# A change to a kernel

A Trainium2 kernel in raw Bass. Each change is traced through the code before it is run; then its result is given, and at the end why.

## The inputs

The reference program's inputs, by name, type and shape:

~~~text
L0_attn_x: float32 [8, 512, 256]
L0_attn_w_dq: float32 [192, 256]
L0_attn_w_uq: float32 [256, 192]
L0_attn_w_dkv: float32 [64, 256]
L0_attn_w_uk: float32 [256, 64]
L0_attn_w_uv: float32 [256, 64]
L0_attn_w_qr: float32 [1024, 192]
L0_attn_w_kr: float32 [1024, 256]
L0_attn_w_out: float32 [256, 256]
L0_ffn_gate_weight: float32 [32, 256]
L0_ffn_gate_up_proj: float32 [32, 192, 256]
L0_ffn_down_proj: float32 [32, 256, 96]
L0_ffn_merge_groups: int32 [32]
L0_ffn_dominant_experts: int32 [8]
L0_c: float32 [8, 256]
L0_wmod: float32 [256, 1536]
~~~

## The kernel

This version passes the check below. Parts that the changes do not touch are left out, as marked.

~~~python
from contextlib import ExitStack
import numpy as np
import concourse.bass as bass
from concourse import mybir
ALU = mybir.AluOpType
ACT = mybir.ActivationFunctionType
AX_X = mybir.AxisListType.X
F32 = mybir.dt.float32
F32R = mybir.dt.float32r
BF16 = mybir.dt.bfloat16
I32 = mybir.dt.int32
P = 128
B, S, E = 8, 512, 256
H, HD, RD = 16, 16, 64
HALF = RD // 2
CQ, CKV = 192, 64
HG = 4
NG = H // HG
DK = RD + HD
TT = S // P
EC = E // P
SCALE = float(1.0 / np.sqrt(DK))
EPS = 1e-5
NX, TOPK, G, FI = 32, 8, 8, 96
FT = G * FI // P
NROPE = 2 * P
NQ = NG * NROPE + H * HD
MASKED = -1.0e30
ST_TILES = []
for _q0 in range(0, S, 2 * P):
    for _j in range(_q0 // P + 2):
        _from = max(_q0, _j * P)
        ST_TILES.append((_j, _from, _q0 + 2 * P - _from, _j * P >= _q0))
NTILE = len(ST_TILES)
PT_COLS = HG * 2 * P
PT_RING = 2
ST_JOBS = [(u, h, min(HG, 512 // t[2])) for u, t in enumerate(ST_TILES) for h in range(0, HG, min(HG, 512 // t[2]))]
NST = len(ST_JOBS)
MAX_JOBS = []
for _h in (0, 2):
    MAX_JOBS += [[(_h, 3)], [(_h, 0), (_h, 2)], [(_h + 1, 3)], [(_h + 1, 0), (_h + 1, 2)], [(_h, 1), (_h + 1, 1)]]
NMAX = len(MAX_JOBS)
MAX_FROM = 2
FULL_RING, PROB_RING, OT_BANKS = 4, 2, 2
INNER_RING = 4
HV = HD + 1
FUSE = [(c, at, min(512, NQ - at)) for c in range(EC) for at in range(0, NQ, 512)]
def project_steps(ahead, g, between=()):
    out = [("rope", ahead, g, 0), ("rotate", ahead, g, 0), *between, ("rope", ahead, g, 1), ("rotate", ahead, g, 1)]
    return out + ([("content", ahead, g)] if g % 2 == 0 else [])
def attend_steps(g, maxima, between={}):
    out, at = [], 0
    for n in range(NST):
        out.append(("score", 0, g, n))
        u = ST_JOBS[n][0]
        if u > 0 and (n + 1 == NST or ST_JOBS[n + 1][0] > u):
            out.append(("value", 0, g, u - 1))
        if n >= MAX_FROM:
            take = len(maxima) * (n - MAX_FROM + 1) // (NST - 1 - MAX_FROM)
            out += maxima[at:take]
            at = take
        out += between.get(n, [])
    return out + [("value", 0, g, NTILE - 1)]
def all_maxima(ahead, g):
    return [("maxima", ahead, g, i) for i in range(NMAX)]
def setup_steps():
    out = [("stats1", 0)] + [("fuse", i) for i in range(len(FUSE))]
    out += [("silu",), ("mod",), ("gates",), ("norm1", 0), ("split_keys",), ("turn1", 0, 0), ("turn1", 0, 1)]
    out += [("latent", 0)] + project_steps(0, 0) + [("heads", 0, 0), ("values", 0, 0), ("values", 0, 1)]
    out += project_steps(0, 1) + [("heads", 0, 1)] + all_maxima(0, 0)
    return out + [("spread",), ("split_ffn",)] + project_steps(0, 2, [("shift", 0, 0)])
def body_steps(last):
    def next_batch(*steps):
        return [] if last else list(steps)
    out = [("loads", 0)] + next_batch(("load_next", 1))
    out += attend_steps(0, all_maxima(0, 1), {6: next_batch(("stats1", 1))})
    out += [("shift", 0, 1), ("heads", 0, 2)] + project_steps(0, 3) + [("attn_out", 0, 0)]
    out += attend_steps(1, all_maxima(0, 2), {4: next_batch(("norm1", 1)),
                                              8: next_batch(("turn1", 1, 0), ("turn1", 1, 1))})
    out += [("shift", 0, 2), ("heads", 0, 3), ("attn_out", 0, 1)]
    out += next_batch(("latent", 1), *project_steps(1, 0))
    out += attend_steps(2, all_maxima(0, 3)) + [("shift", 0, 3)] + next_batch(("heads", 1, 0))
    out += next_batch(*project_steps(1, 1)) + [("attn_out", 0, 2)]
    out += attend_steps(3, next_batch(*all_maxima(1, 0))) + next_batch(("shift", 1, 0), ("heads", 1, 1))
    out += [("attn_out", 0, 3)]
    out += next_batch(("values", 1, 0), ("values", 1, 1), ("rope", 1, 2, 0), ("rotate", 1, 2, 0))
    out += [("mix", 0, 0), ("mix", 0, 1), ("stats2", 0), ("norm2", 0)]
    out += next_batch(("content", 1, 2)) + [("turn2", 0, 0), ("turn2", 0, 1)]
    out += next_batch(("rope", 1, 2, 1), ("rotate", 1, 2, 1))
    out += [("logits", 0, 0), ("logits", 0, 1), ("top", 0)]
    out += [("gate", 0, 0), ("up", 0, 0), ("gate", 0, 1), ("up", 0, 1), ("turn_w", 0), ("gate", 0, 2), ("up", 0, 2)]
    for k in range(3, FT):
        out += [("weigh", 0, k - 3), ("gate", 0, k), ("up", 0, k), ("down", 0, k - 3)]
    for k in range(FT - 3, FT):
        out.append(("weigh", 0, k))
    return out + [("down", 0, k) for k in range(FT - 3, FT)] + [("join", 0, 0), ("join", 0, 1), ("store", 0)]
def banks_of(step):
    kind = step[0]
    if kind in ("rope", "content"):
        return 2
    return int(kind in ("mod", "gates", "turn1", "turn2", "fuse", "latent", "values", "maxima", "shift",
                        "logits", "gate", "up", "turn_w", "weigh"))
def ring_places(steps):
    place, n = {}, 0
    for s in steps:
        for i in range(banks_of(s)):
            place[(*s, i) if banks_of(s) > 1 else s] = n
            n += 1
    return place, n
SETUP, FIRST, LAST = setup_steps(), body_steps(False), body_steps(True)
PLACES = {}
for _name, _steps in (("setup", SETUP), ("body", FIRST), ("last", LAST)):
    PLACES[_name] = ring_places(_steps)
NSETUP, NBODY = PLACES["setup"][1], PLACES["body"][1]
assert NBODY % FULL_RING == 0
class Count:
    def __init__(self, sem, per, by=1):
        self.sem, self.per, self.by = sem, per, by
    def at(self, b, ahead, k):
        return b * (self.per * self.by) + (ahead * self.per + k + 1) * self.by
def block_program(nc, x, wu_t, w_dq, wk_t, wdkv_t, wuk_t, wuv_t, wo_p, gw_t, gup_t, dn_t, groups, chosen,
                  c_t, wmod, cos_t, sin_t, out):
    gates_dram = nc.dram_tensor("gates_scratch", [B, 2 * E], F32, kind="Internal").ap()
    ctx = ExitStack()
    with ctx:
        def sb(name, shape, dt=F32):
            return ctx.enter_context(nc.sbuf_tensor(name, shape, dt))
        def sem(name):
            return ctx.enter_context(nc.semaphore(name))
        wq_hi, wq_lo = sb("wq_hi", [P, EC, NQ], F32R), sb("wq_lo", [P, EC, NQ], F32R)
        wk_hi, wk_lo = sb("wk_hi", [P, EC, NG * NROPE], F32R), sb("wk_lo", [P, EC, NG * NROPE], F32R)
        wd_hi, wd_lo = sb("wd_hi", [P, EC, CKV], F32R), sb("wd_lo", [P, EC, CKV], F32R)
        gu_hi, gu_lo = sb("gu_hi", [P, EC, 2 * G * FI], F32R), sb("gu_lo", [P, EC, 2 * G * FI], F32R)
        gw_hi, gw_lo = sb("gw_hi", [P, EC, NX], F32R), sb("gw_lo", [P, EC, NX], F32R)
        wuk, wuv = sb("wuk", [CKV, E]), sb("wuv", [CKV, E])
        wo = sb("wo", [P, NG, E])
        dn = sb("dn", [P, FT, E])
        spread = sb("spread", [2 * NX, G * FI], F32R)
        table = sb("table", [P, 2, S])
        modT = sb("modT", [P, 8, B])
# ... lines 141 to 150 left out
        h2_hi, h2_lo = sb("h2_hi", [P, EC, S], F32R), sb("h2_lo", [P, EC, S], F32R)
        rot = sb("rot", [P, 2, 2, 4, S])
        con = sb("con", [P, 2, 2, S])
        qh = sb("qh", [P, 2, HG, S], F32R)
        kh = sb("kh", [P, 2, HG, S], F32R)
        pt = sb("pt", [P, PT_RING * PT_COLS])
        inner = pt[:, :].rearrange("p (k s) -> p k s", k=INNER_RING)
        on = sb("on", [P, NG, S])
        small = sb("small", [P, 128])
        sum2 = hf[:, 0, :].rearrange("p (t e) -> p t e", t=2)
        wT = sb("wT", [2 * NX, S], F32R)
        mcol = sb("mcol", [P, 2, HG * TT])
        nm = sb("nm", [HG * TT, 2, P])
        stat, mv = small[:, 0:24].rearrange("p (t k) -> p t k", t=TT), small[:, 24:32].rearrange("p (t k) -> p t k", t=TT)
        veps, rstd = small[:, 32:36], small[:, 36:40]
        lg = sb("lg", [P, TT, NX])
        ex = sb("ex", [P, TT, NX])
        rest = sb("rest", [P, TT, NX])
        top8 = small[:, 40:72].rearrange("p (t k) -> p t k", t=TT)
        mx, den, rden = small[:, 72:76], small[:, 76:80], small[:, 80:84]
        scT = sb("scT", [P, EC, B])
        ct = sb("ct", [P, EC, B])
        gid = small[0:2 * NX, 100:101]
        idx_sb = sb("idx_sb", [1, G], I32)
        grp_i = sb("grp_i", [2 * NX, 1], I32)
        gclamp = rot[0:B, 1, 1, 2:4, :]
        def flat(tile, dims="p a b s"):
            return tile.rearrange(f"{dims} -> {dims[0]} ({dims[2:]})")
        gu_st = [room[:, 0:2 * G * FI] for room in (pt[:, :], flat(on[:, :, :], "p g s"))]
        wk_st = [flat(xr[:, :, :], "p t e"), flat(con[:, :, :, :])[:, 0:NG * NROPE]]
        gnum = flat(con[:, :, :, :])[:, NG * NROPE:NG * NROPE + G * FI]
        rot_flat, at = flat(rot[:, :, :, :, :], "p a b k s"), [0]
        def staged(chunks, n):
            at[0] += chunks * n
            return rot_flat[:, at[0] - chunks * n:at[0]].rearrange("p (c n) -> p c n", c=chunks)
        wu_st, wdq_st, wd_st, gw_st = staged(2, NQ), staged(2, E), staged(EC, CKV), staged(EC, NX)
        wmod_st = staged(EC, 6 * E)
        assert at[0] <= (2 * 2 * 4 - 2) * S
        full = [ctx.enter_context(nc.psum_tensor(f"full{i}", [P, 512], F32)) for i in range(FULL_RING)]
        prob = [ctx.enter_context(nc.psum_tensor(f"prob{i}", [P, 512], F32)) for i in range(PROB_RING)]
        ot = [ctx.enter_context(nc.psum_tensor(f"ot{i}", [P, 512], F32)) for i in range(OT_BANKS)]
        ld_x, ld_mod, ld_q, ld_k, ld_tab, ld_small, ld_ffn, ld_idx = (
            sem(n) for n in ("ld_x", "ld_mod", "ld_q", "ld_k", "ld_tab", "ld_small", "ld_ffn", "ld_idx"))
        x_loaded = Count(sem("x_loaded"), 1, 16)
        res_loaded = Count(sem("res_loaded"), 1, 16)
        gate_loaded = Count(sem("gate_loaded"), 1, 16)
        gates_stored = sem("gates_stored")
        stored = Count(sem("stored"), 1, 16)
        NHD = 6
        heads_loaded = [Count(sem(f"heads_loaded{i}"), NG // 2, 16 * NHD) for i in range(2)]
        shift_loaded = [Count(sem(f"shift_loaded{i}"), NG // 2, 16) for i in range(2)]
        full_sem, prob_sem = sem("full_filled"), sem("prob_filled")
        prob_filled = Count(prob_sem, NG * NST)
        value_added = Count(sem("value_added"), NG * NTILE)
        mix_filled = Count(sem("mix_filled"), 2)
        down_done = Count(sem("down_done"), FT)
# ... lines 207 to 235 left out
        silu_ready, mod_read, mod_ready, gates_read = (sem(n) for n in ("silu_ready", "mod_read", "mod_ready", "gates_read"))
        gates_ready, spread_ready, fuse_read, ffn_split = (
            sem(n) for n in ("gates_ready", "spread_ready", "fuse_read", "ffn_split"))
        waits_passed = sem("waits_passed")
        setup_chain = sem("setup_chain")
# ... lines 241 to 246 left out
        con_ready = Count(sem("con_ready"), NG)
# ... lines 248 to 254 left out
        def full_value(b, part, place):
            if part == "setup":
                return place + 1
            return b * NBODY + (NSETUP + place + 1)
        def bank(part, place):
            return full[(place if part == "setup" else NSETUP + place) % FULL_RING]
        def wait_full(e, b, part, step):
            place = PLACES[part][0][step]
            e.wait_ge(full_sem, full_value(b, part, place))
            return bank(part, place)
        def wait(e, count, b, ahead, k):
            v = count.at(b, ahead, k)
            if not isinstance(v, int) or v > 0:
                e.wait_ge(count.sem, v)
        def wait_alone(e, count, b, ahead, k):
            wait(e, count, b, ahead, k)
            e.sem_inc(waits_passed, 1)
        def reader(step):
            kind, ahead = step[0], step[1] if len(step) > 1 else 0
            return {
                "turn1": lambda: (turned[0], ahead, step[2]),
                "turn2": lambda: (turned[1], ahead, step[2]),
                "latent": lambda: (latent_ready, ahead, 0),
                "values": lambda: (vals_ready, ahead, step[2]),
                "rope": lambda: (rotated, ahead, 2 * step[2] + step[3]),
                "content": lambda: (con_ready, ahead, step[2] + step[3]),
                "maxima": lambda: (max_read, ahead, NMAX * step[2] + step[3]),
                "shift": lambda: (nm_ready, ahead, step[2]),
                "logits": lambda: (logits_read, ahead, step[2]),
                "gate": lambda: (gate_used, ahead, step[2]),
# ... lines 285 to 288 left out
        ORDER = {part: sorted(PLACES[part][0], key=PLACES[part][0].get) for part in PLACES}
        SETUP_READ = {("mod",): (mod_read, 1), ("gates",): (gates_read, 1),
                      **{("fuse", i): (fuse_read, i + 1) for i in range(len(FUSE))}}
        def take_bank(e, b, part, step):
            place = PLACES[part][0][step]
            back = place - FULL_RING
            if back >= 0:
                prev, shift = ORDER[part][back], 0
            elif part == "setup":
                prev = None
            elif isinstance(b, int) and b == 0:
                prev, shift = ORDER["setup"][back], 0
            else:
                prev, shift = ORDER["body"][back], -1
            if prev is not None:
                if prev in SETUP_READ:
                    e.wait_ge(*SETUP_READ[prev])
                else:
                    count, ahead, k = reader(prev)
                    wait(e, count, b, ahead + shift, k)
            return bank(part, place)
        def parts(program):
            def run(e):
                program(e, 0, "setup", SETUP)
                program(e, 0, "body", FIRST)
                with e.Fori(1, B - 1) as b:
                    program(e, b, "body", FIRST)
                program(e, B - 1, "last", LAST)
            return run
        def head_value(b, ahead, g):
            ahead, g = ahead + g // NG, g % NG
            return g % 2, ahead, g // 2
        def wait_parity(e, counts, b, ahead, g):
            par, ahead, k = head_value(b, ahead, g)
            wait(e, counts[par], b, ahead, k)
        block = ctx.enter_context(nc.Block())
        @block.sync
        def _(sp):
            def x_rows(b, ahead):
                return x[bass.ds(b + ahead, 1), :, :].rearrange("o (t p) e -> p (o t) e", p=P)
            sp.dma_start(xn[:, :, :], x_rows(0, 0)).then_inc(x_loaded.sem, 16)
            sp.dma_start(wdq_st[:, 0, :], w_dq[0:P, :]).then_inc(ld_q, 16)
# ... lines 331 to 341 left out
            sp.dma_start(idx_sb[:, :], chosen).then_inc(ld_idx, 16)
            sp.dma_start(wuk[:, :], wuk_t).then_inc(ld_small, 16)
            sp.dma_start(wuv[:, :], wuv_t).then_inc(ld_small, 16)
            sp.dma_start(wo[:, :, :], wo_p.rearrange("g p e -> p g e")).then_inc(ld_small, 16)
            sp.dma_start(grp_i[0:NX, :], groups).then_inc(ld_small, 16)
            sp.dma_start(grp_i[NX:2 * NX, :], groups).then_inc(ld_small, 16)
            sp.wait_ge(ld_idx, 16)
            for g in range(G):
                xp = sp.value_load(idx_sb[0:1, g:g + 1], min_val=0, max_val=NX - 1)
                src = gup_t[bass.ds(xp, 1), :, :].rearrange("o (c p) (a i) -> p (o c) a i", p=P, a=2)
                for c in range(EC):
                    sp.dma_start(gu_st[c].rearrange("p (a g i) -> p g a i", a=2, g=G)[:, g, :, :], src[:, c, :, :])\
                      .then_inc(ld_ffn, 16)
                for r in range(0, FI, 32):
                    row = g * FI + r
                    sp.dma_start(dn[row % P:row % P + 32, row // P, :],
                                 dn_t[bass.ds(xp, 1), r:r + 32, :].rearrange("o r e -> (o r) e")).then_inc(ld_ffn, 16)
            sp.wait_ge(gates_ready, 1)
            sp.dma_start(gates_dram, gclamp[:, 0, :]).then_inc(gates_stored, 16)
            sp.wait_ge(gates_stored, 16)
            sp.wait_ge(key_ones, 1)
            def program(sp, b, part, steps):
                for step in steps:
                    kind, ahead = step[0], step[1] if len(step) > 1 else 0
                    if kind == "heads":
                        g = step[2]
                        par = g % 2
                        wait_alone(sp, prob_filled, b, ahead, (g - 2) * NST + NST - 1)
                        for t, dst in ((0, kh), (1, qh)):
                            wait_alone(sp, rope_ready, b, ahead, 2 * g + t)
                            for half, slot in ((0, 0), (1, 2)):
                                sp.dma_start(dst[half * HALF:(half + 1) * HALF, par, :, :].bitcast(F32),
                                             rot[:, par, t, slot, :]).then_inc(heads_loaded[par].sem, 16)
                        row, pair = (g % 2) * HG * HD, g // 2
                        for t, dst in ((0, kh), (1, qh)):
                            wait_alone(sp, con_ready, b, ahead, 2 * pair + t)
                            sp.dma_start(dst[RD:DK, par, :, :].bitcast(F32), con[row:row + HG * HD, pair, t, :])\
                              .then_inc(heads_loaded[par].sem, 16)
                    elif kind == "shift":
                        g = step[2]
                        wait_alone(sp, nm_ready, b, ahead, g)
                        sp.dma_start(qh[DK:DK + 1, g % 2, :, :].bitcast(F32).rearrange("o h (q t) -> o h q t", q=TT),
                                     nm[:, g % 2, :]).then_inc(shift_loaded[g % 2].sem, 16)
                    elif kind == "loads":
                        wait_alone(sp, stored, b, ahead - 1, 0)
                        wait_alone(sp, down_gated, b, ahead - 1, 1)
                        sp.dma_start(xr[:, :, :], x_rows(b, ahead)).then_inc(res_loaded.sem, 16)
                        sp.dma_start(gate_bc[:, :], gates_dram[bass.ds(b + ahead, 1), :].broadcast_to([P, 2 * E]))\
                          .then_inc(gate_loaded.sem, 16)
                    elif kind == "load_next":
                        if isinstance(b, int) and b == 0:
                            wait_alone(sp, lo_ready[0], b, 0, 1)
                        else:
                            wait_alone(sp, lo_ready[1], b, -1, 1)
                        sp.dma_start(xn[:, :, :], x_rows(b, ahead)).then_inc(x_loaded.sem, 16)
                    elif kind == "store":
                        wait_alone(sp, down_added, b, ahead, 1)
                        sp.dma_start(out[bass.ds(b + ahead, 1), :, :].rearrange("o (t p) e -> p (o t) e", p=P),
                                     xr[:, :, :]).then_inc(stored.sem, 16)
# ... lines 401 to 403 left out
        def _(pool):
# ... lines 405 to 410 left out
            pool.affine_select(out=ident[:, :], in_=ident[:, :], compare_op=ALU.not_equal, fill=1.0, base=0,
                               pattern=[[-1, P]], channel_multiplier=1).then_inc(pool_setup, 1)
            pool.affine_select(out=mask_qk[:, :], in_=mask_qk[:, :], compare_op=ALU.is_ge, fill=MASKED, base=0,
                               pattern=[[-1, P]], channel_multiplier=1)
            pool.affine_select(out=mask_kq[:, :], in_=mask_kq[:, :], compare_op=ALU.is_ge, fill=MASKED, base=0,
                               pattern=[[1, P]], channel_multiplier=-1)
            pool.iota(gnum.rearrange("p (g i) -> p g i", g=G), pattern=[[1, G], [0, FI]], base=0,
                      channel_multiplier=0, allow_small_or_imprecise_dtypes=True).then_inc(pool_setup, 1)
            pool.wait_ge(pool_setup, 5)
            pool.tensor_copy(ident_b[:, :], ident[:, :]).then_inc(consts_ready, 1)
            def program(pool, b, part, steps):
                for step in steps:
                    kind, ahead = step[0], step[1] if len(step) > 1 else 0
                    if kind in ("norm1", "norm2"):
                        i = int(kind[-1]) - 1
                        wait(pool, var_ready[i], b, ahead, 0)
                        pool.tensor_tensor(rstd, veps, half_neg[:, :], ALU.pow).then_inc(rstd_ready[i].sem, 1)
                    elif kind == "rotate":
                        g, t = step[2:]
                        room = rot[:, g % 2, t, :, :]
                        wait(pool, rotated, b, ahead, 2 * g + t)
                        pool.tensor_tensor(room[:, 0, :], room[:, 0, :], room[:, 3, :], ALU.subtract)
                        pool.tensor_tensor(room[:, 2, :], room[:, 2, :], room[:, 1, :], ALU.add)\
                            .then_inc(rope_ready.sem, 1)
            parts(program)(pool)
        @block.scalar
        def _(sc):
            def program(sc, b, part, steps):
                for step in steps:
                    kind, ahead = step[0], step[1] if len(step) > 1 else 0
                    if kind == "silu":
                        sc.wait_ge(ld_mod, 32)
                        sc.activation(scT[:, :, :], ct[:, :, :], ACT.Tanh, scale=0.5).then_inc(tanh_c_ready, 1)
                    elif kind == "split_keys":
                        sc.wait_ge(ld_k, 64)
                        sc.activation(wd_hi[:, :, :], wd_st, ACT.Copy).then_inc(keys_hi_ready, 1)
                        for k in range(EC):
                            sc.activation(wk_hi[:, k, :], wk_st[k], ACT.Copy).then_inc(keys_hi_ready, 1)
                        sc.activation(gw_hi[:, :, :], gw_st, ACT.Copy).then_inc(keys_hi_ready, 1)
                    elif kind == "fuse":
                        i = step[1]
                        ps = wait_full(sc, b, part, step)
                        ec, c0, n = FUSE[i]
                        sc.activation(wq_hi[:, ec, c0:c0 + n], ps[:, 0:n], ACT.Copy).then_inc(fuse_hi_ready, 1)
                    elif kind == "split_ffn":
                        sc.wait_ge(ld_ffn, 16 * 5 * G)
                        for k in range(EC):
                            sc.activation(gu_hi[:, k, :], gu_st[k], ACT.Copy).then_inc(ffn_hi_ready, 1)
                        sc.wait_ge(ffn_split, 2)
                    elif kind in ("turn1", "turn2"):
                        i, c = int(kind[-1]) - 1, step[2]
                        if kind == "turn1" and part == "setup" and c == 0:
                            sc.wait_ge(mod_ready, 1)
                        if c == 0:
                            wait_full(sc, b, part, (kind, ahead, EC - 1))
                        ps = wait_full(sc, b, part, step)
                        sc.activation(hf[:, c, :], ps[:, :], ACT.Identity,
                                      scale=modT[:, 4 * i + 2 + c, bass.ds(b + ahead, 1)],
                                      bias=modT[:, 4 * i + c, bass.ds(b + ahead, 1)]).then_inc(turned[i].sem, 1)
                    elif kind == "latent":
                        wait(sc, vals_ready, b, ahead - 1, 1)
                        ps = wait_full(sc, b, part, step)
                        sc.activation(ckv[:, :], ps[0:CKV, :], ACT.Copy).then_inc(latent_ready.sem, 1)
                    elif kind == "values":
                        i = step[2]
                        wait(sc, value_added, b, ahead, -1)
                        if part == "setup" and i == 0:
                            sc.wait_ge(pool_setup, 4)
                        ps = wait_full(sc, b, part, step)
                        sc.activation(vals[:, 2 * i:2 * i + 2, 0:H * HV].rearrange("p t (h d) -> p t h d", h=H)[:, :, :, 0:HD],
                                      ps[:, :].rearrange("p (t h d) -> p t h d", t=2, h=H), ACT.Copy)\
                          .then_inc(vals_ready.sem, 1)
                    elif kind == "content":
                        g = step[2]
                        wait_parity(sc, heads_loaded, b, ahead - 1, g - 3 + NG)
                        for t in range(2):
                            ps = wait_full(sc, b, part, (*step, t))
                            sc.activation(con[:, g // 2, t, :], ps[:, :], ACT.Copy).then_inc(con_ready.sem, 1)
                    elif kind == "shift":
                        g = step[2]
                        par, back, k = head_value(b, ahead - 1, g - 2 + NG)
                        wait(sc, shift_loaded[par], b, back, k)
                        ps = wait_full(sc, b, part, step)
                        sc.activation(nm[:, g % 2, :], ps[0:HG * TT, 0:P], ACT.Copy, scale=-1.0)\
                          .then_inc(nm_ready.sem, 1)
                    elif kind == "score":
                        g, n = step[2:]
                        u, h0, nh = ST_JOBS[n]
                        w = ST_TILES[u][2]
                        at, cols = (u % PT_RING) * PT_COLS + h0 * w, nh * w
                        wait(sc, value_added, b, ahead, g * NTILE + u - PT_RING)
                        wait(sc, prob_filled, b, ahead, g * NST + n)
                        sc.activation(pt[:, at:at + cols], prob[(g * NST + n) % PROB_RING][:, 0:cols], ACT.Exp,
                                      scale=SCALE).then_inc(exp_ready.sem, 1)
                    elif kind == "top":
# ... lines 506 to 518 left out
        def _(ve):
            chained = [0]
            def chain(instruction):
                chained[0] += 1
                instruction.then_inc(setup_chain, 1)
                ve.wait_ge(setup_chain, chained[0])
            ve.memset(kh[64:P, :, :, :].bitcast(F32), 1.0)
            ve.memset(qh[64:P, :, :, :].bitcast(F32), 0.0).then_inc(key_ones, 1)
            def program(ve, b, part, steps):
                for step in steps:
                    kind, ahead = step[0], step[1] if len(step) > 1 else 0
                    if kind == "silu":
                        ve.wait_ge(tanh_c_ready, 1)
                        chain(ve.scalar_tensor_tensor(scT[:, :, :], scT[:, :, :], 1.0, ct[:, :, :], ALU.add, ALU.mult))
                        ve.tensor_scalar(scT[:, :, :], scT[:, :, :], 0.5, None, ALU.mult).then_inc(silu_ready, 1)
                    elif kind == "split_keys":
                        ve.wait_ge(keys_hi_ready, 2 + EC)
                        ve.tensor_tensor(wd_lo[:, :, :], wd_st, wd_hi[:, :, :], ALU.subtract)
                        for k in range(EC):
                            ve.tensor_tensor(wk_lo[:, k, :], wk_st[k], wk_hi[:, k, :], ALU.subtract)
                        ve.tensor_tensor(gw_lo[:, :, :], gw_st, gw_hi[:, :, :], ALU.subtract).then_inc(keys_split, 1)
                    elif kind == "mod":
                        ps = wait_full(ve, b, part, step)
                        v = ps[:, 0:8 * B].rearrange("p (c b) -> p c b", b=B)
                        chain(ve.tensor_copy(modT[:, :, :], v))
                        ve.sem_inc(mod_read, 1)
                        for c in (2, 6):
                            last = ve.tensor_scalar(modT[:, c:c + 2, :], modT[:, c:c + 2, :], 1.0, None, ALU.add)
                        last.then_inc(mod_ready, 1)
                    elif kind == "gates":
                        ps = wait_full(ve, b, part, step)
                        ve.tensor_scalar(gclamp[:, 0, :], ps[0:B, :], 0.0, 2.0, ALU.is_ge, ALU.mult)
                        chain(ve.tensor_copy(gclamp[:, 1, :], ps[0:B, :]))
                        ve.sem_inc(gates_read, 1)
                        chain(ve.scalar_tensor_tensor(gclamp[:, 1, :], gclamp[:, 1, :], -1.0, gclamp[:, 1, :],
                                                      ALU.mult, ALU.max))
                        chain(ve.tensor_scalar(gclamp[:, 1, :], gclamp[:, 1, :], 0.25, None, ALU.max))
                        ve.scalar_tensor_tensor(gclamp[:, 0, :], gclamp[:, 0, :], -1.0, gclamp[:, 1, :],
                                                ALU.add, ALU.mult).then_inc(gates_ready, 1)
                    elif kind == "spread":
                        ve.wait_ge(ld_small, 16 * 5)
                        ve.wait_ge(pool_setup, 5)
                        chain(ve.tensor_copy(gid, grp_i[:, :]))
                        ve.tensor_scalar(spread[:, :], gnum[0:2 * NX, :], gid, None, ALU.is_equal)\
                          .then_inc(spread_ready, 1)
                    elif kind == "fuse":
                        i = step[1]
                        ps = wait_full(ve, b, part, step)
                        ec, c0, n = FUSE[i]
                        ve.wait_ge(fuse_hi_ready, i + 1)
                        ve.tensor_tensor(wq_lo[:, ec, c0:c0 + n], ps[:, 0:n], wq_hi[:, ec, c0:c0 + n],
                                         ALU.subtract).then_inc(fuse_read, 1)
                    elif kind == "split_ffn":
                        for k in range(EC):
                            ve.wait_ge(ffn_hi_ready, k + 1)
                            ve.tensor_tensor(gu_lo[:, k, :], gu_st[k], gu_hi[:, k, :], ALU.subtract)\
                              .then_inc(ffn_split, 1)
                    elif kind in ("stats1", "stats2"):
                        i = int(kind[-1]) - 1
                        if i == 0:
# ... lines 579 to 586 left out
                        wait(ve, aggregated[i], b, ahead, 0)
                        ve.tensor_scalar(veps, mv[:, :, 1], EPS, None, ALU.add).then_inc(var_ready[i].sem, 1)
                    elif kind in ("norm1", "norm2"):
                        i = int(kind[-1]) - 1
                        src = xr if i else xn
                        wait(ve, rstd_ready[i], b, ahead, 0)
                        for t in range(TT):
                            last = ve.tensor_scalar(xn[:, t, :], src[:, t, :], mv[:, t, 0:1], rstd[:, t:t + 1],
                                                    ALU.subtract, ALU.mult)
                        last.then_inc(normed[i].sem, 1)
                    elif kind in ("turn1", "turn2"):
                        i, c = int(kind[-1]) - 1, step[2]
                        hi, lo = ((h1_hi, h1_lo), (h2_hi, h2_lo))[i]
                        wait(ve, turned[i], b, ahead, c)
                        ve.tensor_copy(hi[:, c, :], hf[:, c, :]).then_inc(hi_ready[i].sem, 1)
                        wait(ve, hi_ready[i], b, ahead, c)
                        ve.tensor_tensor(lo[:, c, :], hf[:, c, :], hi[:, c, :], ALU.subtract)\
                          .then_inc(lo_ready[i].sem, 1)
                    elif kind == "rotate":
                        g, t = step[2:]
                        if part == "setup" and (g, t) == (0, 0):
                            ve.wait_ge(ld_tab, 32)
                        if part == "setup" and (g, t) == (1, 1):
                            ve.wait_ge(gates_stored, 16)
                        wait_parity(ve, heads_loaded, b, ahead - 1, g - 2 + NG)
                        for half in range(2):
                            ps = wait_full(ve, b, part, ("rope", *step[1:], half))
                            last = ve.tensor_tensor(rot[:, g % 2, t, 2 * half:2 * half + 2, :],
                                                    ps[:, :].unsqueeze(1).broadcast_to([P, 2, S]), table[:, :, :],
                                                    ALU.mult)
                        last.then_inc(rotated.sem, 1)
                    elif kind == "maxima":
                        g, i = step[2:]
                        ps = wait_full(ve, b, part, step)
                        if i == 0:
                            wait(ve, nm_ready, b, ahead, g - 2)
                        at = 0
                        pieces = MAX_JOBS[i]
                        if len(pieces) == 2 and pieces[0][1] == pieces[1][1]:
                            (h, q), w = pieces[0], (pieces[0][1] + 1) * P
                            dst = mcol[:, g % 2, :].rearrange("p (h q) -> p q h", h=HG)[:, q, h:h + 2]
                            last = ve.reduce_max(dst, ps[:, 0:2 * w].rearrange("p (h k) -> p h k", h=2), AX_X)
                        else:
                            for h, q in pieces:
                                w = (q + 1) * P
                                last = ve.reduce_max(mcol[:, g % 2, h * TT + q:h * TT + q + 1], ps[:, at:at + w], AX_X)
                                at += w
                        last.then_inc(max_read.sem, 1)
                    elif kind == "attn_out":
                        g = step[2]
                        o = ot[g % OT_BANKS]
                        wait_alone(ve, value_added, b, ahead, g * NTILE + NTILE - 1)
                        ve.stream_shuffle(on[:, g, :], o[:, :], [HD] * 32).then_inc(sums_moved.sem, 1)
                        wait(ve, sums_moved, b, ahead, g)
                        ve.reciprocal(on[:, g, :], on[:, g, :]).then_inc(sums_inverted.sem, 1)
                        wait(ve, sums_inverted, b, ahead, g)
                        ve.tensor_tensor(on[:, g, :], o[:, :], on[:, g, :], ALU.mult).then_inc(attn_ready.sem, 1)
                    elif kind == "mix":
                        i = step[2]
# ... lines 646 to 650 left out
                        gate = gate_bc[:, 0:E].unsqueeze(1).broadcast_to([P, 2, E])
                        ve.tensor_tensor(sum2[:, :, :], ps[:, :].rearrange("p (t e) -> p t e", t=2), gate, ALU.mult)\
                          .then_inc(mix_gated.sem, 1)
                        wait(ve, mix_gated, b, ahead, i)
# ... lines 655 to 666 left out
                    elif kind == "top":
# ... lines 668 to 673 left out
                        for t in range(TT):
                            last = ve.max(top8[:, t, :], ex[:, t, :])
                        last.then_inc(top_found.sem, 1)
                        wait_alone(ve, top_found, b, ahead, 0)
# ... lines 678 to 683 left out
                        wait(ve, top_removed, b, ahead, 0)
                        ve.scalar_tensor_tensor(rest[:, :, :], rest[:, :, :], 0.0, ex[:, :, :], ALU.is_lt, ALU.mult)\
                          .then_inc(top_kept.sem, 1)
                        wait(ve, top_kept, b, ahead, 0)
                        wait(ve, sum_inverted, b, ahead, 0)
                        ve.tensor_tensor(rest[:, :, :], rest[:, :, :], bc(rden), ALU.mult)\
                          .then_inc(weights_ready.sem, 1)
                    elif kind == "turn_w":
# ... lines 692 to 695 left out
                    elif kind == "gate":
                        k = step[2]
                        wait(ve, tanh_ready, b, ahead, k)
                        ps, room = bank(part, PLACES[part][0][step]), inner[:, k % INNER_RING, :]
                        ve.scalar_tensor_tensor(room, room, 1.0, ps[:, :], ALU.add, ALU.mult)\
                          .then_inc(gate_used.sem, 1)
# ... lines 702 to 708 left out
                    elif kind == "weigh":
# ... lines 710 to 712 left out
                        room = inner[:, k % INNER_RING, :]
                        ve.tensor_tensor(room, room, ps[:, :], ALU.mult).then_inc(inner_ready.sem, 1)
                    elif kind == "join":
                        i = step[2]
# ... lines 717 to 727 left out
        def _(pe):
            def three(ps, whi, wlo, xhi, xlo, ready=lambda c: None):
                for c in range(EC):
                    ready(c)
                    pe.matmul(ps, wlo(c), xhi(c), start=c == 0, stop=False)
                    pe.matmul(ps, whi(c), xlo(c), start=False, stop=False)
                    last = pe.matmul(ps, whi(c), xhi(c), start=False, stop=c == EC - 1)
                return last
            def columns(hi, lo, c0, n):
                return (lambda c: hi[:, c, c0:c0 + n]), (lambda c: lo[:, c, c0:c0 + n])
            rows1 = (lambda c: h1_hi[:, c, :]), (lambda c: h1_lo[:, c, :])
            rows2 = (lambda c: h2_hi[:, c, :]), (lambda c: h2_lo[:, c, :])
            def program(pe, b, part, steps):
                for step in steps:
# ... lines 742 to 786 left out
                    elif kind == "rope":
                        g, t = step[2:]
                        hi, lo = ((wk_hi, wk_lo), (wq_hi, wq_lo))[t]
                        if part == "setup" and t == 1:
                            pe.wait_ge(fuse_read, len(FUSE))
                        for half in range(2):
                            ps = take_bank(pe, b, part, (*step, half))
# ... lines 794 to 864 left out
                    elif kind == "mix":
                        i = step[2]
                        for t in range(2):
                            tok = (2 * i + t) * P
                            for g in range(NG):
                                if (i, t) == (0, 0):
                                    wait(pe, attn_ready, b, ahead, max(g, NG - OT_BANKS))
                                last = pe.matmul(ot[i][:, t * E:(t + 1) * E], on[:, g, tok:tok + P], wo[:, g, :],
                                                 start=g == 0, stop=g == NG - 1)
# ... lines 874 to 884 left out
                    elif kind in ("gate", "up"):
# ... lines 886 to 889 left out
                        at = (kind == "up") * G * FI + k * P
                        three(ps[:, :], *columns(gu_hi, gu_lo, at, P), *rows2).then_inc(full_sem, 1)
                    elif kind == "turn_w":
                        wait(pe, weights_ready, b, ahead, 0)
# ... lines 894 to 897 left out
                    elif kind == "weigh":
                        k = step[2]
                        wait(pe, wT_lo_ready, b, ahead, 0)
                        if isinstance(b, int) and b == 0 and k == 0:
                            pe.wait_ge(spread_ready, 1)
                        ps = take_bank(pe, b, part, step)
                        pe.matmul(ps[:, :], spread[:, k * P:(k + 1) * P], wT[:, :], start=True, stop=True)\
# ... lines 905 to 916 left out
_OUT = (B, S, E)
def kernel(L0_attn_x, L0_attn_w_dq, L0_attn_w_uq, L0_attn_w_dkv, L0_attn_w_uk, L0_attn_w_uv, L0_attn_w_qr,
# ... lines 919 to 922 left out
    def rope_rows(w):
        w = np.asarray(w)
        return w.reshape(NG, HG, 2, HALF, w.shape[1]).transpose(0, 2, 3, 1, 4).reshape(NG * NROPE, w.shape[1])
    def content_rows(w):
        w = np.asarray(w)
        return w.reshape(NG, HG, HD, w.shape[1]).transpose(0, 2, 1, 3).reshape(H * HD, w.shape[1])
# ... lines 929 to 952 left out
    for name, a in data.items():
        a = np.ascontiguousarray(a)
        arrays[f"{name}_dram"] = a
        args.append(nc.dram_tensor(f"{name}_dram", a.shape, mybir.dt.from_np(a.dtype), kind="ExternalInput").ap())
    out = nc.dram_tensor("out_dram", _OUT, F32, kind="ExternalOutput").ap()
# ... lines 958 to 961 left out
~~~

## The check

Each version is built for the chip and then run in the instruction-level simulator with its race detector on. The run must end, and the outputs must be finite and agree with the reference within bounds. A version can fail by a data race, a semaphore race, a deadlock, NaN or inf, wrong values, a read of memory that it has not written, or a refusal by the build. The simulator fills memory that was never written with NaN and refuses most reads of bytes that still belong to an earlier tile.

## Change 1, to the kernel above

~~~diff
--- before.py
+++ after.py
@@ -64,11 +64,14 @@
 def all_maxima(ahead, g):
     return [("maxima", ahead, g, i) for i in range(NMAX)]
 def setup_steps():
-    out = [("stats1", 0)] + [("fuse", i) for i in range(len(FUSE))]
-    out += [("silu",), ("mod",), ("gates",), ("norm1", 0), ("split_keys",), ("turn1", 0, 0), ("turn1", 0, 1)]
+    out = [("stats1", 0), ("fuse", 0), ("norm1", 0)] + [("fuse", i) for i in range(1, len(FUSE))]
+    out += [("silu",), ("mod",), ("turn1", 0, 0), ("turn1", 0, 1), ("split_keys",), ("gates",)]
     out += [("latent", 0)] + project_steps(0, 0) + [("heads", 0, 0), ("values", 0, 0), ("values", 0, 1)]
-    out += project_steps(0, 1) + [("heads", 0, 1)] + all_maxima(0, 0)
-    return out + [("spread",), ("split_ffn",)] + project_steps(0, 2, [("shift", 0, 0)])
+    out += project_steps(0, 1) + [("heads", 0, 1)]
+    maxima = all_maxima(0, 0)
+    out += maxima[:5] + [("rope", 0, 2, 0), ("rotate", 0, 2, 0)] + maxima[5:]
+    out += [("rope", 0, 2, 1), ("shift", 0, 0), ("rotate", 0, 2, 1), ("content", 0, 2), ("spread",)]
+    return out + [("split_ffn",)]
 def body_steps(last):
     def next_batch(*steps):
         return [] if last else list(steps)
@@ -77,8 +80,8 @@
     out += [("shift", 0, 1), ("heads", 0, 2)] + project_steps(0, 3) + [("attn_out", 0, 0)]
     out += attend_steps(1, all_maxima(0, 2), {4: next_batch(("norm1", 1)),
                                               8: next_batch(("turn1", 1, 0), ("turn1", 1, 1))})
-    out += [("shift", 0, 2), ("heads", 0, 3), ("attn_out", 0, 1)]
-    out += next_batch(("latent", 1), *project_steps(1, 0))
+    out += [("shift", 0, 2), ("heads", 0, 3)]
+    out += next_batch(("latent", 1), *project_steps(1, 0)) + [("attn_out", 0, 1)]
     out += attend_steps(2, all_maxima(0, 3)) + [("shift", 0, 3)] + next_batch(("heads", 1, 0))
     out += next_batch(*project_steps(1, 1)) + [("attn_out", 0, 2)]
     out += attend_steps(3, next_batch(*all_maxima(1, 0))) + next_batch(("shift", 1, 0), ("heads", 1, 1))
@@ -173,19 +176,19 @@
         gid = small[0:2 * NX, 100:101]
         idx_sb = sb("idx_sb", [1, G], I32)
         grp_i = sb("grp_i", [2 * NX, 1], I32)
-        gclamp = rot[0:B, 1, 1, 2:4, :]
         def flat(tile, dims="p a b s"):
             return tile.rearrange(f"{dims} -> {dims[0]} ({dims[2:]})")
         gu_st = [room[:, 0:2 * G * FI] for room in (pt[:, :], flat(on[:, :, :], "p g s"))]
         wk_st = [flat(xr[:, :, :], "p t e"), flat(con[:, :, :, :])[:, 0:NG * NROPE]]
         gnum = flat(con[:, :, :, :])[:, NG * NROPE:NG * NROPE + G * FI]
         rot_flat, at = flat(rot[:, :, :, :, :], "p a b k s"), [0]
+        gates, gates_abs = (room[0:B, 2 * G * FI:2 * G * FI + 2 * E] for room in (pt[:, :], flat(on[:, :, :], "p g s")))
         def staged(chunks, n):
             at[0] += chunks * n
             return rot_flat[:, at[0] - chunks * n:at[0]].rearrange("p (c n) -> p c n", c=chunks)
         wu_st, wdq_st, wd_st, gw_st = staged(2, NQ), staged(2, E), staged(EC, CKV), staged(EC, NX)
         wmod_st = staged(EC, 6 * E)
-        assert at[0] <= (2 * 2 * 4 - 2) * S
+        assert at[0] <= 2 * 2 * 4 * S
         full = [ctx.enter_context(nc.psum_tensor(f"full{i}", [P, 512], F32)) for i in range(FULL_RING)]
         prob = [ctx.enter_context(nc.psum_tensor(f"prob{i}", [P, 512], F32)) for i in range(PROB_RING)]
         ot = [ctx.enter_context(nc.psum_tensor(f"ot{i}", [P, 512], F32)) for i in range(OT_BANKS)]
@@ -357,7 +360,7 @@
                     sp.dma_start(dn[row % P:row % P + 32, row // P, :],
                                  dn_t[bass.ds(xp, 1), r:r + 32, :].rearrange("o r e -> (o r) e")).then_inc(ld_ffn, 16)
             sp.wait_ge(gates_ready, 1)
-            sp.dma_start(gates_dram, gclamp[:, 0, :]).then_inc(gates_stored, 16)
+            sp.dma_start(gates_dram, gates).then_inc(gates_stored, 16)
             sp.wait_ge(gates_stored, 16)
             sp.wait_ge(key_ones, 1)
             def program(sp, b, part, steps):
@@ -547,13 +550,13 @@
                         last.then_inc(mod_ready, 1)
                     elif kind == "gates":
                         ps = wait_full(ve, b, part, step)
-                        ve.tensor_scalar(gclamp[:, 0, :], ps[0:B, :], 0.0, 2.0, ALU.is_ge, ALU.mult)
-                        chain(ve.tensor_copy(gclamp[:, 1, :], ps[0:B, :]))
+                        ve.tensor_scalar(gates, ps[0:B, :], 0.0, 2.0, ALU.is_ge, ALU.mult)
+                        chain(ve.tensor_copy(gates_abs, ps[0:B, :]))
                         ve.sem_inc(gates_read, 1)
-                        chain(ve.scalar_tensor_tensor(gclamp[:, 1, :], gclamp[:, 1, :], -1.0, gclamp[:, 1, :],
+                        chain(ve.scalar_tensor_tensor(gates_abs, gates_abs, -1.0, gates_abs,
                                                       ALU.mult, ALU.max))
-                        chain(ve.tensor_scalar(gclamp[:, 1, :], gclamp[:, 1, :], 0.25, None, ALU.max))
-                        ve.scalar_tensor_tensor(gclamp[:, 0, :], gclamp[:, 0, :], -1.0, gclamp[:, 1, :],
+                        chain(ve.tensor_scalar(gates_abs, gates_abs, 0.25, None, ALU.max))
+                        ve.scalar_tensor_tensor(gates, gates, -1.0, gates_abs,
                                                 ALU.add, ALU.mult).then_inc(gates_ready, 1)
                     elif kind == "spread":
                         ve.wait_ge(ld_small, 16 * 5)
@@ -606,8 +609,6 @@
                         g, t = step[2:]
                         if part == "setup" and (g, t) == (0, 0):
                             ve.wait_ge(ld_tab, 32)
-                        if part == "setup" and (g, t) == (1, 1):
-                            ve.wait_ge(gates_stored, 16)
                         wait_parity(ve, heads_loaded, b, ahead - 1, g - 2 + NG)
                         for half in range(2):
                             ps = wait_full(ve, b, part, ("rope", *step[1:], half))
~~~

### Trace

1. The diff, in order.
 - `setup_steps`, first lines: `norm1` moves up behind `fuse` 0, both `turn1` steps move before `split_keys`, and `gates` moves behind it. Touches the `full` banks, `xn`, `hf`, `modT`, and the `wd`/`wk`/`gw` staging.
 - `setup_steps`, tail: rope and rotate (2,0) now stand among the maxima, and rope and rotate (2,1) behind them. `shift` moves between rope (2,1) and its rotate. `content` of group 2 now stands before `spread` and `split_ffn`. Touches `con`, `gnum`, `rot`, `nm`, `full`.
 - `body_steps`: `attn_out` 1 moves behind `latent` 1 and the group 0 projections.
 - `gclamp` in `rot` goes away. `gates` and `gates_abs` are rows 0 to 7 of `pt` and `on`, columns 1536 to 2047.
 - The staging bound rises to the whole of `rot`.
 - The store to `gates_dram` and the vector `gates` block use the new names.
 - `rotate` loses `ve.wait_ge(gates_stored, 16)`.

2. Early `norm1` and `turn1`: can the engines wait in a ring?
 - Scalar order is fuse, silu, turn1, split_keys. Vector order is stats1, fuse 0, norm1, fuse 1 to 5, silu, mod, turn1, split_keys, gates.
 - Scalar `turn1` waits `mod_ready`, which vector raises in `mod`, before its own `turn1`. Vector `turn1` waits `turned` from scalar.
 - Vector `split_keys` waits `keys_hi_ready` at 2 + EC = 4. Scalar raises that in its next step and needs only `ld_k` for it.
 - Vector `norm1` waits `rstd_ready` from the pool engine, which waits `var_ready` from vector's earlier `stats1`.
 - Each of these waits points to an earlier step, or to another engine's part of the same step that does not wait back, so no ring is closed here. The TensorE lines for these kinds are left out.

3. Bank places. The setup and body lists still hold the same steps, so `NSETUP` and `NBODY` keep their values and the assertion on `NBODY` stands. `take_bank` derives the previous user from the new order, so bank reuse follows the new list.

4. The gates rooms. `pt` has `PT_RING * PT_COLS` = 2 × 1024 = 2048 columns and `on` has 4 × 512 = 2048.
 - `gu_st` takes columns 0 to 1535 of each and the gates take 1536 to 2047, so they do not overlap.
 - The rooms are first written by `tensor_scalar(gates, ...)` and by `chain(ve.tensor_copy(gates_abs, ...))`. The chain waits on completion before `gates_abs` is read.
 - Operands are SBUF plus one PSUM tensor, all starting at partition 0, as VectorE allows.

5. Can the attention overwrite `gates` in `pt` before the store has read it? The sync engine runs `sp.wait_ge(gates_stored, 16)` before its program, so every `heads` DMA is issued after the store has landed. An exponential into `pt` waits `prob_filled` for a score. A score needs `qh` and `kh`, which those DMAs fill. The printed chain closes it, although the TensorE lines of `score` are left out. `on[:, 3, :]` is written by `attn_out`, still later.

6. The removed `gates_stored` wait guarded `rot[0:B, 1, 1, 2:4, :]`. No gates data lies there now. What else lies under `rotate`?
 - The staging sums to 2560 + 512 + 128 + 64 + 3072 = 6336 columns, below 8192. `wmod_st` is columns 3264 to 6335.
 - Rotate (1,0) writes columns 4096 to 6143 and rotate (1,1) writes 6144 to 8191. Both wait `full_sem` for a rope place that follows the gates place. The Trainium skill's TensorE page states that matmuls complete in program order, so the gates matmuls have read `wmod_st` by then.
 - `wd_st` and `gw_st` are read by vector in `split_keys`, and vector's chained waits in `gates` come after those reads and before the rotates; scalar's reads precede via `keys_hi_ready`.

7. The moved `content`. Which bytes does it write, and who still needs them?
 - `con` is [P, 2, 2, 512], flat 2048 columns. `gnum` is columns `NG * NROPE` = 1024 to 1024 + 768 − 1 = 1791.
 - Scalar `content` of g = 2 writes `con[:, g // 2, t, :]` = `con[:, 1, t, :]`: columns 1024 to 1535 for t = 0 and 1536 to 2047 for t = 1. Together these cover all of `gnum`.
 - `gnum` is written by the pool `iota` and read by vector in `spread`: `ve.tensor_scalar(spread[:, :], gnum[0:2 * NX, :], gid, None, ALU.is_equal)`.
 - Question: what makes the scalar write come after the vector read?

8. In the old order the tail of places was rope (2,0) halves 0 and 1, shift, rope (2,1) halves 0 and 1, content 0, content 1. Content 0's place less four is rope (2,0) half 1, whose reader is `rotated` with index 2·2 + 0. Vector raised that after `spread`. So `take_bank` put the content matmul, and hence scalar's copy, behind the read of `gnum`.

9. In the new order the tail is maxima 9, rope (2,1) halves 0 and 1, shift, content 0, content 1.
 - Content 0's place less four is maxima 9, released by `max_read`. Content 1's is rope (2,1) half 0, released by `rotated` index 5.
 - Vector runs `spread` after rotate (2,1), so neither value shows that `spread` has run.
 - Scalar's own waits in `content` are `wait_parity(sc, heads_loaded, b, ahead - 1, g - 3 + NG)` and `wait_full`. With g = 2 the first becomes group 3 of batch −1: parity 1, k = 1, value (−2 + 1 + 1) × 96 = 0, so it is skipped.
 - Scalar's previous step, `shift`, waits only for a full bank, beyond a skipped `shift_loaded`.

10. Could the reverse order hold, with `spread` always after the copies? Vector waits in `spread` for `ld_small` at 80 and `pool_setup` at 5, neither raised by scalar's `content`. Rotate (2,1) before it waits `heads_loaded` of group 0 and the rope banks. No printed `con_ready` wait is on vector. So the write of columns 1024 to 1791, rows 0 to 63, and the read of the same bytes have no order either way. If the copy goes first, `spread` compares key content with group numbers, and the result is also wrong.

11. The remaining `body_steps` move. Vector's `attn_out` 1 now follows the rotates of the next batch's group 0. Those need rope matmuls issued after attention 1, and attention 2 uses `ot[0]`, released by `attn_out` 0. `attn_out` 1 frees `ot[1]` before attention 3 needs it. No ring appears in the printed lines.

12. Weighing. The gates rooms, removed wait and staging hold. The `con` reuse does not: scalar's `content` for group 2 and vector's `spread` touch the same SBUF bytes with no semaphore path between them, on every schedule. Wrong expert weights would be the later effect, behind the detector's report. A data race on `con`/`gnum` is forecast, met first in setup.

Verdict before the run: it fails with a data race (chance of passing: 4 in 100).

### Result

The version failed with a data race.

~~~text
RaceCondition: Single-core race (core 0)
READ(con) without proper synchronization with prior op WRITE(con) which is Activation instruction #20, but this READ is only synchronized with Activation instructions through #18.
Prior Instruction I-847 : ACT Activation wait:S[full_filled]>=39 out=[dt.float32@con_set+1024:[[2048, 128], [1, 512]]] in=[dt.float32@full2_set:[[512, 128], [1, 512]], 0, 1, 0] func=ActivationFunctionType.Copy  update:S[con_ready]++1
Current Instruction I-1744 : DVE TensorScalarPtr wait:S[setup_chain]>=6 out=[dt.float32r@spread_set:[[768, 64], [1, 768]]] in=[dt.float32@con_set+1024:[[2048, 64], [1, 768]], dt.float32@small_set+100:[[128, 64], [1, 1]]] op0=AluOpType.is_equal reverse0=False op1=AluOpType.bypass reverse1=False apply_transpose=False is_tensor_scalar_addr=False is_scalar_tensor_tensor=False is_tensor_tensor_scan=False negate_second_output=False  update:S[spread_ready]++1
~~~

## Trying a fix

Step 9 of the trace found this. ACT I-847, `full_filled` >= 39, is `content` 2 with t = 0; DVE I-1744 is the `gnum` read in `spread`. Content 0's bank waits on maxima 9, so `spread` must precede that maxima on the vector engine.

~~~diff
--- before.py
+++ after.py
@@ -70,6 +70,6 @@
     out += project_steps(0, 1) + [("heads", 0, 1)]
     maxima = all_maxima(0, 0)
-    out += maxima[:5] + [("rope", 0, 2, 0), ("rotate", 0, 2, 0)] + maxima[5:]
-    out += [("rope", 0, 2, 1), ("shift", 0, 0), ("rotate", 0, 2, 1), ("content", 0, 2), ("spread",)]
+    out += maxima[:5] + [("rope", 0, 2, 0), ("rotate", 0, 2, 0), ("spread",)] + maxima[5:]
+    out += [("rope", 0, 2, 1), ("shift", 0, 0), ("rotate", 0, 2, 1), ("content", 0, 2)]
     return out + [("split_ffn",)]
 def body_steps(last):
~~~

Vector now reads `gnum` before maxima 9 raises `max_read` to 10. TensorE waits for that count before content 0, and scalar's copy waits for its matmul, so both copies follow the read. `spread` takes no bank, so places stay, and its loads are issued before any `heads` DMA, so no ring forms. The remaining risk is a second fault in the body, where `attn_out` 1 moved and the left-out lines matter. Chance of passing: 86 in 100.

The patched version passed the check.

The run confirms that the printed order has no race or deadlock in the simulator; the patched version was not run on a chip. The patch cures the fault. It gives up running maxima 5 to 9 and rotate (2,1) before `spread` and its `ld_small` wait. The cause's "`spread` must precede that maxima" is too strong: a scalar wait on `spread_ready` would also order the copies. The forecast's TensorE wait rests on left-out lines.

## Why change 1 failed

The code and the message give the rule: bytes reused by another engine need a semaphore path from their last read. Before the change there were two: `rotated` of (2,0), and scalar's `sc.wait_ge(ffn_split, 2)` before its `content`, raised by vector after `spread`.

A chip could give wrong results too: the Trainium skill's architecture page calls engines independent and unsynchronised access to the same memory a real hazard. Group numbers could be overwritten before they are read.

The trace in hindsight. Steps 7 to 10 decided it: the overlap of `con` and `gnum`, the bank released by maxima 9, and the skipped `heads_loaded` wait. Step 8 names one of the two old paths and misses scalar's `ffn_split` wait, which the change moved behind `content`. Steps 2, 5, 6, 8, 9 and 11 leaned on left-out TensorE lines; for steps 8 and 9 these are the lines that take the banks of `content`. The patched version keeps the gates rooms, the removed `gates_stored` wait and the `attn_out` move, so its simulator pass supports those closings.

To carry over. When steps are reordered in a kernel whose bank-reuse waits follow step order, check each staging buffer that was protected through such a wait: find which reader now releases the overwriting step's bank, and whether that reader runs after the staged data's last read. If it does not, some other semaphore path must order the overwrite after that read.
